# A change to a kernel

A Trainium2 kernel in Tile for eight cores. Each change is traced through the code before it is run; then its result is given, and at the end why.

## The inputs

From the reference program:

~~~python
kernel_name = 'mk_adaln_d1_jaxref_r4_a8c630'
_drawn_inputs = setup_float32
def setup_float32(seed: int=0):
    np.random.seed(seed)
    _w = jnp.asarray
    def _L0_attn_setup():
        import jax, jax.numpy as jnp
        import numpy as np
        B, S, DIM = (2, 512, 256)
        H, DH = (16, 64)
        WIN = 128
        key = jax.random.key(0)
        k1, k2, k3 = jax.random.split(key, 3)
        x = jax.random.normal(k1, (B, S, DIM), dtype=jnp.float32)
        Wqkv = jax.random.normal(k2, (DIM, 3 * H * DH), dtype=jnp.float32) * DIM ** (-0.5)
        Wout = jax.random.normal(k3, (H * DH, DIM), dtype=jnp.float32) * (H * DH) ** (-0.5)
        return {'x': x, 'Wqkv': Wqkv, 'Wout': Wout}
    _L0_attn_in = _L0_attn_setup()
    def _L0_ffn_setup():
        import math
        import jax, jax.numpy as jnp
        import numpy as np
        B, L, D, FF, E, K = (4, 512, 256, 1024, 8, 2)
        CAPACITY_FACTOR = 1.25
        T = B * L
        CAP = math.ceil(CAPACITY_FACTOR * T * K / E)
        key = jax.random.key(0)
        ks = jax.random.split(key, 7)
        return {'h': jax.random.normal(ks[0], (B, L, D), dtype=jnp.float32), 'gate_w': 0.02 * jax.random.normal(ks[1], (E, D), dtype=jnp.float32), 'gate_b': jnp.zeros((E,), dtype=jnp.float32), 'W1': 0.02 * jax.random.normal(ks[2], (E, D, FF), dtype=jnp.float32), 'b1': jnp.zeros((E, FF), dtype=jnp.float32), 'W2': 0.02 * jax.random.normal(ks[3], (E, FF, D), dtype=jnp.float32), 'b2': jnp.zeros((E, D), dtype=jnp.float32)}
    _L0_ffn_in = _L0_ffn_setup()
    _L0_c = _w((lambda *s: np.random.randn(*s).astype(np.float32) * 0.05)(2, 256))
    _L0_wmod = _w((lambda *s: np.random.randn(*s).astype(np.float32) * 0.05)(256, 6 * 256) * 256 ** (-0.5))
    _d = {'L0_attn_x': _L0_attn_in['x'], 'L0_attn_Wqkv': _L0_attn_in['Wqkv'], 'L0_attn_Wout': _L0_attn_in['Wout'], 'L0_ffn_gate_w': _L0_ffn_in['gate_w'], 'L0_ffn_gate_b': _L0_ffn_in['gate_b'], 'L0_ffn_W1': _L0_ffn_in['W1'], 'L0_ffn_b1': _L0_ffn_in['b1'], 'L0_ffn_W2': _L0_ffn_in['W2'], 'L0_ffn_b2': _L0_ffn_in['b2'], 'L0_c': _L0_c, 'L0_wmod': _L0_wmod}
    _x0 = _d['L0_attn_x']
    _d['L0_attn_x'] = jax.random.normal(jax.random.fold_in(jax.random.key(0), 1), (2, 2048, 256), dtype=_x0.dtype)
    del _x0
    return _d
def setup_float32(seed=0):
    import zlib
    import numpy as np
    out = dict(_drawn_inputs(seed))
    spreads = {'L0_ffn_gate_b': (0.0, 0.8), 'L0_ffn_b1': (0.0, 0.8), 'L0_ffn_b2': (0.0, 0.8)}
    factors = {'L0_ffn_gate_w': 5.811, 'L0_ffn_W1': 7.522, 'L0_ffn_W2': 6.024}
    for name, (base, spread) in spreads.items():
        noise = np.random.default_rng([zlib.crc32(name.encode()), seed]).standard_normal(out[name].shape)
        drawn = base * np.exp(spread * noise) if base else spread * noise
        out[name] = jnp.asarray(drawn.astype(out[name].dtype))
    for name, factor in factors.items():
        out[name] = (out[name] * factor).astype(out[name].dtype)
    return out
def setup_inputs():
    return {k: jnp.asarray(v).astype(jnp.bfloat16) for k, v in setup_float32(0).items()}
~~~

## The kernel

This version passes the check below. Parts that the changes do not touch are left out, as marked.

~~~python
import concourse.bass as bass
import concourse.tile as tile
from concourse import mybir
BF = mybir.dt.bfloat16
HF = mybir.dt.float16
F32 = mybir.dt.float32
U32 = mybir.dt.uint32
I32 = mybir.dt.int32
ACTF = mybir.ActivationFunctionType
ALU = mybir.AluOpType
# ... lines 11 to 16 stand in the diff
        "L0_c": ("core_a", None),
    }
def kernel(tc, ins, outs):
    nc = tc.nc
    x = ins["L0_attn_x"]
    Wqkv, Wout = ins["L0_attn_Wqkv"], ins["L0_attn_Wout"]
# ... lines 23 to 28 left out
    with tc.sbuf_pool(name="const", bufs=1) as cp, tc.sbuf_pool(name="work", bufs=2) as wp, \
            tc.psum_pool(name="ps", bufs=1) as pp:
        bufs = {"s": 3, "a": 4, "acc": 1}
        def psum(tag, shape, dt, name):
            return pp.tile(shape, dt, name=name, tag=tag, bufs=bufs[tag])
# ... lines 34 to 50 left out
        wout_sb = cp.tile([128, 8, 256], BF, name="wout_sb")
# ... lines 52 to 58 left out
        b2n = cp.tile([128, 256], BF, name="b2n")
        nc.gpsimd.memset(b2n[:], 0.0)
        nc.sync.dma_start(out=b2n[0:8, :], in_=b2[:, :])
        w1_sb = cp.tile([128, 8, 2, 1024], BF, name="w1_sb")
        w2_sb = cp.tile([128, 8, 8, 256], BF, name="w2_sb")
# ... lines 64 to 79 left out
        nc.gpsimd.affine_select(out=ident[:], in_=ones_f[:], compare_op=ALU.is_equal, fill=0.0, base=0,
                                pattern=[[-1, 128]], channel_multiplier=1)
        ones_b = cp.tile([128, 128], BF, name="ones_b")
        nc.vector.memset(ones_b[:], 1.0)
        tri_b = cp.tile([128, 128], BF, name="tri_b")
        nc.gpsimd.affine_select(out=tri_b[:], in_=ones_b[:], compare_op=ALU.is_ge, fill=0.0, base=0,
                                pattern=[[1, 128]], channel_multiplier=-1)
        iota8 = cp.tile([128, 8], F32, name="iota8")
# ... lines 88 to 95 stand in the diff
        nc.vector.memset(ptab[:, 0:1], 0.0)
        nc.vector.memset(ptab[:, 4:5], 0.0)
        flag = cp.tile([128, 1], F32, name="flag")
        nc.vector.tensor_copy(flag[:], ptab[:, bass.ds(pid_v, 1)])
        lt_i = cp.tile([128, 8, 8], F32, name="lt_i")
# ... lines 101 to 104 left out
        nc.vector.tensor_copy(ltm[:], lt_i[:].rearrange("p j r -> p (j r)")[:, bass.ds(pid_v * 8, 8)])
        fmask = cp.tile([128, 1], F32, name="fmask")
        nc.vector.tensor_scalar(out=fmask[:], in0=flag[:], scalar1=-1.0, scalar2=1e30, op0=ALU.add, op1=ALU.mult)
        one_c = cp.tile([128, 1], F32, name="one_c")
        nc.vector.memset(one_c[:], 1.0)
        zero8 = cp.tile([128, 8], F32, name="zero8")
# ... lines 111 to 115 left out
        ident_b = cp.tile([128, 128], BF, name="ident_b")
# ... lines 117 to 143 left out
        def gate(g, m):
            shape = list(m.shape)
# ... lines 146 to 157 left out
        h_n = cp.tile([128, 5, 256], HF, name="h_n")
        hT = cp.tile([128, 2, 640], HF, name="hT")
# ... lines 160 to 164 left out
        def ln1(blocks, between=lambda: None):
            n = len(blocks)
            lo, hi = min(blocks), max(blocks) + 1
# ... lines 168 to 182 left out
            nc.scalar.activation(out=h_n[:, last, :], in_=x_sb[:, last, :], func=ACTF.Identity, scale=rs1[:, last - lo:last - lo + 1],
                                 bias=nmr[:, 0:1])
            i0, i1 = lo, hi
            for k in range(2):
# ... lines 187 to 190 left out
                dst, src = hT[:, k, i0 * 128:i1 * 128], tp[:, 0:(i1 - i0) * 128]
# ... lines 192 to 204 left out
        def emit(g, n=1000):
            for _ in range(n):
                if next(g, "end") == "end":
                    return
# ... lines 209 to 213 left out
        v_sb = cp.tile([128, 5, 16, 65], HF, name="v_sb")
# ... lines 215 to 217 left out
        def v_half(j, hf):
            yield "psum"
            ps = psum(side[0], [128, 512], F32, "vps")
# ... lines 221 to 225 left out
            src = ps[:].rearrange("p (h d) -> p h d", d=64)
# ... lines 227 to 235 left out
        def qk_pair(hf, p):
            q0 = 256 * hf
            ps = psum("a", [128, 512], F32, "qps")
# ... lines 239 to 243 left out
            ps = psum("a", [128, 512], F32, "kps")
# ... lines 245 to 249 left out
        def attn_scores(hf, p):
            pss = [psum("s", [128, 512], F32, "sps%d" % h) for h in range(2)]
# ... lines 252 to 260 left out
            for b in range(2):
                sgn = 1 if b == 0 else -1
                nc.gpsimd.affine_select(out=pt[:, :, :, b, :], in_=pt[:, :, :, b, :], compare_op=ALU.is_ge, fill=0.0,
                                        base=(-1 if b == 0 else 0), pattern=[[0, 2], [0, 2], [-sgn, 128]],
                                        channel_multiplier=sgn)
# ... lines 266 to 291 left out
        def sums_in_range(hf):
            rec = rec_all[:, hf].rearrange("p a b c -> p (a b c)")
            cl = wp.tile([128, 32], F32, name="cl", bufs=1)
            nc.vector.tensor_scalar(out=cl[:], in0=rec, scalar1=1.0 / 32768.0, scalar2=64.0, op0=ALU.max, op1=ALU.min)
            yield
            eq = wp.tile([128, 32], F32, name="eq", bufs=1)
            nc.vector.tensor_tensor(out=eq[:], in0=cl[:], in1=rec, op=ALU.is_equal)
            yield "psum"
            ps = psum("a", [1, 32], F32, "okp")
            nc.tensor.matmul(ps[:], lhsT=one_c[:], rhs=eq[:], start=True, stop=True)
            yield
            ok = wp.tile([1, 1], I32, name="ok")
            nc.vector.tensor_reduce(out=ok[:], in_=ps[:], op=ALU.min, axis=AX.X)
            yield
            oks[hf] = nc.values_load_multi_w_load_instructions(ok[0:1, 0:1], min_val=0, max_val=128,
                                                               skip_runtime_bounds_check_because="a count of 128 rows")[1][0]
        def attend_safe(hf, acc):
# ... lines 309 to 319 left out
            with tc.For_i(0, 8) as p:
# ... lines 321 to 324 left out
                for i in range(2):
# ... lines 326 to 335 left out
                    for base, sgn in ((-1, 1), (128, -1)):
                        nc.gpsimd.affine_select(out=s3, in_=s3, compare_op=ALU.is_ge, fill=-1e30, base=base,
                                                pattern=[[0, 2], [sgn, 256]], channel_multiplier=-sgn)
# ... lines 339 to 362 left out
        b1f = cp.tile([128, 8, 8], F32, name="b1f")
# ... lines 364 to 387 left out
        def prep_gb():
            yield "psum"
            gp = psum(side[0], [128, 512], F32, "gp")
            mod_rows(gp, 0, 5)
            yield
            yield from gate(gb_b[:], gp[:, 0:256])
        def prep_gate():
# ... lines 395 to 398 left out
            ps = psum(side[0], [128, 256], BF, "gwp")
# ... lines 400 to 423 left out
        h2b = cp.tile([128, 4, 256], BF, name="h2b")
        lg = cp.tile([128, 4, 8], F32, name="lg")
        def post(hf, acc):
# ... lines 427 to 463 left out
        def modulate(i, on_dve):
            hm_ = wp.tile([128, 256], F32, name="hmod", bufs=2)
            if on_dve:
                nc.vector.scalar_tensor_tensor(out=hm_[:], in0=x1[:, i, :], scalar=mv2[:, i, 0:1], in1=cbR[:], op0=ALU.subtract, op1=ALU.mult)
                yield
                nc.vector.scalar_tensor_tensor(out=h2b[:, i, :], in0=hm_[:], scalar=rs2[:, i:i + 1], in1=sbR[:], op0=ALU.mult, op1=ALU.add)
            else:
                nc.scalar.activation(out=hm_[:], in_=x1[:, i, :], func=ACTF.Identity, scale=rs2[:, i:i + 1], bias=mb2[:, i:i + 1])
                yield
                nc.gpsimd.tensor_tensor(out=hm_[:], in0=hm_[:], in1=cbR[:], op=ALU.mult)
                yield
                nc.gpsimd.tensor_tensor(out=h2b[:, i, :], in0=hm_[:], in1=sbR[:], op=ALU.add)
            yield
        m8 = cp.tile([128, 4, 8], F32, name="m8")
        ix = cp.tile([128, 4, 8], U32, name="ix")
        oh = cp.tile([128, 4, 3, 8], BF, name="oh")
        slot = cp.tile([128, 4, 2], F32, name="slot")
# ... lines 481 to 486 stand in the diff
            bl = slice(2 * hf, 2 * hf + 2)
            for i in range(2 * hf, 2 * hf + 2):
                nc.vector.max(out=m8[:, i, :], in_=lg[:, i, :])
            yield
            for i in range(2 * hf, 2 * hf + 2):
                nc.vector.max_index(out=ix[:, i, :], in_max=m8[:, i, :], in_values=lg[:, i, :])
            yield
            nc.vector.tensor_tensor(out=oh[:, bl, 0:2, :], in0=ix[:, bl, 0:2].unsqueeze(3).to_broadcast([128, 2, 2, 8]),
                                    in1=iota8[:].unsqueeze(1).unsqueeze(1).to_broadcast([128, 2, 2, 8]), op=ALU.is_equal)
            yield
            nc.vector.tensor_tensor(out=oh[:, bl, 2, :], in0=oh[:, bl, 0, :], in1=oh[:, bl, 1, :], op=ALU.add)
            yield "psum"
            ps = psum("a", [128, 512], F32, "cps")
            f = lambda i: oh[:, 2 * hf + i].rearrange("p c e -> p (c e)")
            nc.tensor.matmul(ps[:, 48:72], lhsT=ones_b[:], rhs=f(0), start=True, stop=False)
            nc.tensor.matmul(ps[:, 48:72], lhsT=ones_b[:], rhs=f(1), start=False, stop=True)
            nc.tensor.matmul(ps[:, 0:24], lhsT=tri_b[:], rhs=f(0), start=True, stop=True)
            nc.tensor.matmul(ps[:, 24:48], lhsT=ones_b[:], rhs=f(0), start=True, stop=False)
            nc.tensor.matmul(ps[:, 24:48], lhsT=tri_b[:], rhs=f(1), start=False, stop=True)
            yield
            cc = cc_[hf]
# ... lines 508 to 524 stand in the diff
            yield
            sl2 = wp.tile([128, 2, 2, 8], F32, name="sl2")
            nc.vector.tensor_tensor(out=sl2[:], in0=sl[:].unsqueeze(2).to_broadcast([128, 2, 2, 8]), in1=oh[:, bl, 0:2, :], op=ALU.mult)
            yield
            nc.vector.tensor_reduce(out=slot[:, bl, :], in_=sl2[:], op=ALU.add, axis=AX.X)
            yield
        def probs():
            ex = wp.tile([128, 4, 8], F32, name="ex", bufs=1)
            nc.vector.tensor_tensor(out=ex[:], in0=m8[:], in1=m8[:, :, 0:1].to_broadcast([128, 4, 8]), op=ALU.subtract)
            yield
            nc.scalar.activation(out=ex[:], in_=ex[:], func=ACTF.Exp)
            yield
            yield
            se = wp.tile([128, 4, 1], F32, name="se", bufs=1)
            nc.vector.tensor_reduce(out=se[:], in_=ex[:], op=ALU.add, axis=AX.X)
            yield
            nc.vector.reciprocal(out=se[:], in_=se[:])
            yield
            nc.vector.tensor_tensor(out=prb[:], in0=ex[:, :, 0:2], in1=se[:].to_broadcast([128, 4, 2]), op=ALU.mult)
            yield
        ybT = [cp.tile([128, 2, 768], BF, name="ybT%d" % h) for h in range(2)]
        ytiles = []
        engs = {"pe": (nc.tensor, ENG.PE), "act": (nc.scalar, ENG.Activation), "dve": (nc.vector, ENG.DVE)}
        one_i = cp.tile([1, 2], I32, name="one_i")
        nc.vector.memset(one_i[:], 1)
        nc.vector.memset(one_i[:, 1:2], 256)
        why = "constants, or counts and bases of 256 tokens"
        consts = {key: nc.values_load_multi_w_load_instructions(one_i[0:1, :], engines=[et], min_val=1, max_val=256,
                                                                skip_runtime_bounds_check_because=why)[1]
                  for key, (_, et) in engs.items()}
        def y_psum(tag):
# ... lines 556 to 563 stand in the diff
            if waiting and not psum_ok:
                return
            waiting.clear()
            while chain:
                try:
                    if next(chain[0]):
                        waiting.append(1)
# ... lines 571 to 678 stand in the diff
            cnt2 = cp.tile([128, 16], F32, name="cnt2")
            nc.vector.tensor_tensor(out=cnt2[:], in0=cc_[0][:, 2, 0:16], in1=cc_[1][:, 2, 0:16], op=ALU.add)
            with tc.collective(replica_groups=[list(range(8))], shared_outs=[every[:]], sems=1) as cc:
                (recv,) = cc.sems
                inc = cc.remote_dma_broadcast_einops(every[:], cnt2[:], remote_sem=recv, repeat="R p f -> S p R f")
                cc.wait_inc(recv, inc, acquire=[every[:]])
            yield
        def keep_weights():
            base = cp.tile([128, 16], F32, name="base")
            ev2 = cp.tile([128, 16, 8], F32, name="ev2")
            nc.vector.tensor_tensor(out=ev2[:], in0=every[:].rearrange("p r f -> p f r"),
                                    in1=ltm[:].unsqueeze(1).to_broadcast([128, 16, 8]), op=ALU.mult)
# ... lines 691 to 694 left out
            nc.vector.tensor_tensor(out=base1[:], in0=base[:], in1=cc_[0][:, 2, 0:16], op=ALU.add)
            pos = cp.tile([128, 4, 16], F32, name="pos")
            for hf, b in ((0, base), (1, base1)):
                nc.vector.tensor_tensor(out=pos[:, 2 * hf:2 * hf + 2, :], in0=cc_[hf][:, 0:2, 0:16],
                                        in1=b[:].unsqueeze(1).to_broadcast([128, 2, 16]), op=ALU.add)
                yield
            nc.vector.scalar_tensor_tensor(out=pos[:], in0=pos[:], scalar=CAP, in1=oh[:, :, 0:2, :].rearrange("p i c e -> p i (c e)"),
                                           op0=ALU.is_le, op1=ALU.mult)
            yield
            nc.vector.tensor_reduce(out=cw[:], in_=pos[:].rearrange("p i (c e) -> p i c e", c=2), op=ALU.add, axis=AX.X)
            yield
# ... lines 706 to 712 stand in the diff
            ohs_ = late["ohs"]
            for i in range(2):
                for ch in range(2):
                    nc.gpsimd.tensor_scalar(out=ohs_[:, hf, i, ch, :], in0=iotaS[:], scalar1=slot[:, 2 * hf + i, ch:ch + 1], scalar2=None,
                                            op0=ALU.is_equal)
                    yield
        def diagonals(hf):
            if hf == 0:
                late["diag"] = wp.tile([128, 4, 2, 128], BF, name="diag", tag="ohw", bufs=1)
            diag = late["diag"]
            for i in range(2):
                for ch in range(2):
                    b = 2 * hf + i
                    nc.vector.tensor_scalar(out=diag[:, b, ch, :], in0=ident_b[:], scalar1=cw[:, b, ch:ch + 1], scalar2=None, op0=ALU.mult)
                yield
        def weights(hf):
            ohs_, diag = late["ohs"], late["diag"]
            for j in range(2):
                wps = psum("a", [128, 2, 256], F32, "wps")
                for s in range(2):
                    for i in range(2):
                        for ch in range(2):
                            q = 2 * j + s
                            nc.tensor.matmul(wps[:, s, i * 128:(i + 1) * 128], lhsT=ohs_[:, hf, i, ch, q * 128:(q + 1) * 128],
                                             rhs=diag[:, 2 * hf + i, ch, :], start=(ch == 0), stop=(ch == 1))
                    yield
                nc.scalar.copy(out=ohT[hf][:, 2 * j:2 * j + 2, :], in_=wps[:])
                yield
        res = [cp.tile([128, 2, 256], BF, name="res%d" % h) for h in range(2)]
        def combine(hf):
            yb = wp.tile([128, 4, 256], BF, name="yb", bufs=1)
            for j in range(2):
                yt = psum("a", [128, 2, 256], BF, "ytp")
                for s in range(2):
                    for k in range(2):
                        q = 2 * j + s
                        nc.tensor.transpose(yt[:, s, k * 128:(k + 1) * 128], ybT[hf][:, k, q * 128:(q + 1) * 128], ident_b[:])
                yield
                nc.vector.tensor_tensor(out=yb[:, 2 * j:2 * j + 2, :], in0=yt[:], in1=gb_b[:].unsqueeze(1).to_broadcast([128, 2, 256]), op=ALU.mult)
                yield
            yield
            for i in range(2):
                ps = psum("a", [128, 256], F32, "fps")
                for s in range(4):
                    nc.tensor.matmul(ps[:], lhsT=ohT[hf][:, s, i * 128:(i + 1) * 128], rhs=yb[:, s, :], start=(s == 0), stop=(s == 3))
                yield
                yield
                nc.vector.tensor_tensor(out=res[hf][:, i, :], in0=ps[:], in1=x1[:, 2 * hf + i, :], op=ALU.add)
                yield
        of = out[:, :, :].rearrange("b s d -> (b s) d").rearrange("(r i p) d -> p r i d", r=8, p=128)
        def send(hf, work=()):
            fin = cp.tile([128, 2, 8, 256], BF, name="fin%d" % hf, tag="wqkv_sb" if hf == 0 else "kq")
            with tc.collective(replica_groups=[list(range(8))], shared_outs=[fin[:, 0], fin[:, 1]], sems=2) as cc:
                for w in work:
                    emit(w)
                incs = [cc.remote_dma_broadcast_einops(fin[:, i], res[hf][:, i, :], remote_sem=cc.sems[i], repeat="R p f -> S p R f")
                        for i in range(2)]
                for i in range(2):
                    cc.wait_inc(cc.sems[i], incs[i], acquire=[fin[:, i]])
            for i in range(2):
                nc.sync.dma_start(out=of[:, :, 2 * hf + i, :], in_=fin[:, i])
        for j in (1, 2, 0):
            for h in range(2):
                emit(v_half(j, h))
        seq = [(hf, p) for hf in range(2) for p in range(8)]
        pts, os_, oTs, accs = {}, {}, {}, {}
        N = len(seq)
        def at(t, n, mid=lambda: None):
            ns = [n] * 4 if isinstance(n, int) else list(n)
            def rest(psum_ok=False):
                for _ in range(ns.pop(0)):
                    fill(psum_ok or t >= 9 or side[0] == "acc")
            def project(u):
                hf, p = seq[u]
                if p == 0:
                    accs[hf] = psum("acc", [128, 2, 256], F32, "acc")
                attn_proj(p, oTs.pop(u), accs[hf])
            if t + 1 < N:
                qk_pair(*seq[t + 1])
                if t == 11:
                    while chain:
                        fill()
                    project(7)
                    with tc.If(oks[0] < 128, preferred_fallthrough_block=True):
                        attend_safe(0, accs[0])
                    chain.extend([post(0, accs[0]), routing(0)])
                rest(True)
            if t - 2 in pts:
                os_[t - 2] = attn_av(*seq[t - 2], pts.pop(t - 2))
                rest()
            if t < N:
                pts[t] = attn_scores(*seq[t])
                rest()
            mid()
            if t - 3 in os_:
                oTs[t - 3] = attn_tr(*seq[t - 3], os_.pop(t - 3))
# ... lines 809 to 815 stand in the diff
        for t in range(9):
            if t == 4:
                side[0] = "a"
            at(t, 1 if t < 6 else 2)
            if 2 <= t:
                nc.gpsimd.tensor_tensor(out=woutg[:, t - 2, :], in0=wout_sb[:, t - 2, :], in1=ga_b[:], op=ALU.mult)
        nc.gpsimd.tensor_tensor(out=woutg[:, 7, :], in0=wout_sb[:, 7, :], in1=ga_b[:], op=ALU.mult)
        while chain:
            fill()
        chain.append(sums_in_range(0))
        at(9, (0, 0, 0, 1))
        at(10, (1, 1, 1, 0))
        at(11, (2, 0, 1, 3))
        m0, m1 = modulate(0, False), modulate(1, True)
        at(12, (1, 1, 0, 2))
        emit(m1, 1)
        at(13, (2, 1, 1, 1), lambda: emit(m0, 2))
        at(14, (1, 1, 1, 1), lambda: emit(m0))
        at(15, (0, 0, 0), lambda: (emit(m1), ex.load(0), ex.pick(0), ex.pick(1)))
        while chain:
            fill()
        ex.gather(0)
        y_psum("a")
        at(16, 0)
        ex.pick(2)
# ... lines 841 to 881 stand in the diff
~~~

## The check

Each version is built for the chip and then run in the instruction-level simulator with its race detector on. The run must end, and the outputs must be finite and agree with the reference within bounds. A version can fail by a data race, a semaphore race, a deadlock, NaN or inf, wrong values, a read of memory that it has not written, or a refusal by the build. The simulator fills memory that was never written with NaN and refuses most reads of bytes that still belong to an earlier tile. Tile gives a tile its slot at its first write; tiles of one tag take their slots in the order in which the code first writes them, while other ready work may be reordered; a deadlock over slots is found when the kernel is built.

## Change 1, to the kernel above

~~~diff
--- before.py
+++ after.py
@@ -11,6 +11,7 @@
 AX = mybir.AxisListType
 ENG = mybir.EngineType
 CAP = 640.0
+E0 = 4
 def input_shard_spec():
     return {
         "L0_attn_x": ("core_a", None, None),
@@ -88,8 +89,8 @@
         nc.gpsimd.iota(iota8[:], pattern=[[1, 8]], base=0, channel_multiplier=0, allow_small_or_imprecise_dtypes=True)
         iotaS = cp.tile([128, 512], HF, name="iotaS")
         nc.gpsimd.iota(iotaS[:], pattern=[[1, 512]], base=1, channel_multiplier=0, allow_small_or_imprecise_dtypes=True)
-        iota1 = cp.tile([128, 256], HF, name="iota1")
-        nc.gpsimd.iota(iota1[:], pattern=[[1, 256]], base=1, channel_multiplier=0, allow_small_or_imprecise_dtypes=True)
+        iota1 = cp.tile([128, 512], HF, name="iota1")
+        nc.gpsimd.iota(iota1[:], pattern=[[1, 512]], base=1, channel_multiplier=0, allow_small_or_imprecise_dtypes=True)
         nc.gpsimd.memset(b1n[64:128, :], 0.0)
         ptab = cp.tile([128, 8], F32, name="ptab")
         nc.vector.memset(ptab[:], 1.0)
@@ -481,6 +482,9 @@
         prb = cp.tile([128, 4, 2], F32, name="prb")
         cc_ = [cp.tile([128, 3, 24], F32, name="cc%d" % h) for h in range(2)]
         nb = [cp.tile([128, 2, 8], I32, name="nb%d" % h) for h in range(2)]
+        n0m = cp.tile([128, 8], F32, name="n0m")
+        nc.vector.memset(n0m[:], 0.0)
+        n0i = cp.tile([128, 8], I32, name="n0i")
         incs = {}
         done = set()
         def routing(hf):
@@ -508,17 +512,31 @@
             nc.vector.tensor_copy(cc[:].rearrange("p i f -> p (i f)"), ps[:, 0:72])
             yield
             n_e = cc[:, 2, 16:24]
-            nc.vector.tensor_scalar(out=nb[hf][:, 0, :], in0=n_e, scalar1=1.0, scalar2=None, op0=ALU.max)
             inc = incs[hf] = wp.tile([128, 8], F32, name="inc")
-            nc.vector.tensor_tensor_scan(out=inc[:], data0=n_e, data1=zero8[:], initial=0.0, op0=ALU.add, op1=ALU.add)
-            yield
-            nc.vector.tensor_tensor(out=nb[hf][:, 1, :], in0=inc[:], in1=n_e, op=ALU.subtract)
-            done.add(hf)
+            if hf == 0:
+                nc.vector.tensor_scalar(out=nb[0][:, 0, :], in0=n_e, scalar1=1.0, scalar2=None, op0=ALU.max)
+                nc.vector.tensor_tensor_scan(out=inc[:], data0=n_e, data1=zero8[:], initial=0.0, op0=ALU.add, op1=ALU.add)
+                yield
+                nc.vector.tensor_tensor(out=nb[0][:, 1, :], in0=inc[:], in1=n_e, op=ALU.subtract)
+                yield
+                nc.vector.tensor_copy(n0m[:, E0:8], n_e[:, E0:8])
+                nc.vector.tensor_copy(n0i[:], n_e)
+            else:
+                nr = wp.tile([128, 8], F32, name="nr", bufs=1)
+                m = 8 - E0
+                nc.vector.tensor_copy(nr[:, 0:m], n_e[:, E0:8])
+                nc.vector.tensor_copy(nr[:, m:8], n_e[:, 0:E0])
+                nc.vector.scalar_tensor_tensor(out=nb[1][:, 0, :], in0=n_e, scalar=1.0, in1=n0m[:], op0=ALU.max, op1=ALU.add)
+                yield
+                nc.vector.tensor_tensor_scan(out=inc[:], data0=nr[:], data1=zero8[:], initial=0.0, op0=ALU.add, op1=ALU.add)
+                nc.vector.tensor_tensor(out=nb[1][:, 1, E0:8], in0=inc[:, 0:m], in1=nr[:, 0:m], op=ALU.subtract)
+                nc.vector.tensor_tensor(out=nb[1][:, 1, 0:E0], in0=inc[:, m:8], in1=nr[:, m:8], op=ALU.subtract)
+                done.add(1)
             yield
         def places(hf):
             bl = slice(2 * hf, 2 * hf + 2)
             cc, inc = cc_[hf], incs[hf]
-            nc.vector.tensor_tensor(out=inc[:], in0=inc[:], in1=cc[:, 2, 16:24], op=ALU.subtract)
+            nc.vector.tensor_copy(inc[:], nb[hf][:, 1, :])
             yield
             sl = wp.tile([128, 2, 8], F32, name="sl")
             nc.vector.tensor_tensor(out=sl[:], in0=cc[:, 0:2, 16:24], in1=inc[:].unsqueeze(1).to_broadcast([128, 2, 8]), op=ALU.add)
@@ -556,8 +574,6 @@
             y = psum(tag, [128, 2, 256], F32, "y_" + tag)
             nc.tensor.matmul(y[:].rearrange("p a b -> p (a b)"), lhsT=wz[:, 0:128], rhs=wz[:], start=True, stop=True)
             ytiles.append(y)
-        def ytile(e):
-            return ytiles[0 if e % 2 == 0 or e == 1 else 1]
         chain = []
         waiting = []
         def fill(psum_ok=True):
@@ -571,108 +587,181 @@
                     return
                 except StopIteration:
                     chain.pop(0)
+        late = {}
+        jobs = [(0, e) for e in range(E0)] + [(2, e) for e in range(E0, 8)] + [(1, e) for e in range(E0)]
+        G = len(jobs)
         class Experts:
             def __init__(self, rates):
                 self.rates = rates
                 self.shp, self.ns, self.base, self.posr = {}, {}, {}, {}
                 self.ohe, self.xg, self.hm = {}, {}, {}
             def load(self, hf):
-                self.posr[hf] = wp.tile([128, 2, 8], F32, name="posr")
-                nc.vector.tensor_tensor(out=self.posr[hf][:], in0=cc_[hf][:, 0:2, 16:24], in1=oh[:, 2 * hf:2 * hf + 2, 2, :], op=ALU.mult)
-                ld = lambda r, et, lo, hi: nc.values_load_multi_w_load_instructions(
-                    nb[hf][0:1, r, :], engines=[et], min_val=lo, max_val=hi, skip_runtime_bounds_check_because=why)[1]
-                self.ns[hf] = {key: ld(0, engs[key][1], 1, 256) for key in ("dve", "pe", "act")}
-                self.base[hf] = ld(1, ENG.Activation, 0, 512)
-            def pick(self, e):
+                self.posr[hf] = wp.tile([128, 2, 8], F32, name="posr%d" % hf, bufs=1)
+                oh2 = oh[:, 2 * hf:2 * hf + 2, 2, :]
+                if hf == 0:
+                    nc.vector.tensor_tensor(out=self.posr[0][:], in0=cc_[0][:, 0:2, 16:24], in1=oh2, op=ALU.mult)
+                else:
+                    p1 = wp.tile([128, 2, 8], F32, name="posq", bufs=1)
+                    nc.vector.tensor_tensor(out=p1[:], in0=cc_[1][:, 0:2, 16:24], in1=n0m[:].unsqueeze(1).to_broadcast([128, 2, 8]), op=ALU.add)
+                    nc.vector.tensor_tensor(out=self.posr[1][:], in0=p1[:], in1=oh2, op=ALU.mult)
+                ld = lambda ap, et, lo, hi: nc.values_load_multi_w_load_instructions(
+                    ap, engines=[et], min_val=lo, max_val=hi, skip_runtime_bounds_check_because=why)[1]
+                es = slice(0, E0 if hf == 0 else 8)
+                self.ns[hf] = {key: ld(nb[hf][0:1, 0, es], engs[key][1], 1, 512) for key in ("dve", "pe", "act")}
+                self.base[hf] = ld(nb[hf][0:1, 1, :], ENG.Activation, 0, 512)
+                if hf == 1:
+                    self.n0 = ld(n0i[0:1, E0:8], ENG.Activation, 0, 256)
+            def pick(self, g):
+                hf, e = jobs[g]
+                both = hf == 2
+                src = self.ns[min(hf, 1)]
                 for key in ("dve", "pe", "act"):
                     eng = engs[key][0]
                     one, step = consts[key]
-                    n = self.ns[e // 8][key][e % 8]
-                    r = (e % 4) * 2
-                    self.shp[key, e] = eng.shape_register(r)
-                    if key == "act":
-                        eng.move_shape([self.shp[key, e]], [[(one, n)]])
+                    n = src[key][e]
+                    r = (g % 4) * 2
+                    self.shp[key, g] = eng.shape_register(r)
+                    if key == "act" or (both and key == "dve"):
+                        eng.move_shape([self.shp[key, g]], [[(one, n)]])
                     elif key == "pe":
-                        self.shp["pe0", e] = eng.shape_register(r + 1)
-                        eng.move_shape([self.shp[key, e], self.shp["pe0", e]], [[(one, n)], [(0, n)]])
+                        self.shp["pe0", g] = eng.shape_register(r + 1)
+                        eng.move_shape([self.shp[key, g], self.shp["pe0", g]], [[(one, n)], [(0, n)]])
                     else:
-                        self.shp["dve2", e] = eng.shape_register(r + 1)
-                        eng.move_shape([self.shp[key, e], self.shp["dve2", e]], [[(one, n)], [(step, 2), (one, n)]])
-                sdve = self.shp["dve", e]
-                self.ohe[e] = []
-                for i in range(2):
-                    o = wp.tile([128, 256], BF, name="ohe%d" % i, bufs=3)
-                    nc.vector.tensor_scalar(out=o[:].shape_from_register(sdve), in0=iota1[:].shape_from_register(sdve),
-                                            scalar1=self.posr[e // 8][:, i, e % 8:e % 8 + 1], scalar2=None, op0=ALU.is_equal)
-                    self.ohe[e].append(o)
-            def gather(self, e):
-                hf, spe = e // 8, self.shp["pe", e]
-                ps = psum("a", [128, 2, 256], F32, "xps")
-                ohe = self.ohe.pop(e)
+                        self.shp["dve2", g] = eng.shape_register(r + 1)
+                        eng.move_shape([self.shp[key, g], self.shp["dve2", g]], [[(one, n)], [(step, 2), (one, n)]])
+                sdve = self.shp["dve", g]
+                self.ohe[g] = []
+                for b in ((0, 1), (2, 3), (0, 1, 2, 3))[hf]:
+                    wide = 512 if both else 256
+                    if both:
+                        tag = "h_n" if b < 2 else "hT"
+                        if tag not in late:
+                            late[tag] = cp.tile([128, 2, 512], BF, name="ohm" + tag, tag=tag)
+                        o = late[tag][:, b % 2, :] if g % 2 == 0 else wp.tile([128, 512], BF, name="ohm%d" % b, bufs=1)[:]
+                    else:
+                        o = wp.tile([128, 256], BF, name="ohe%d" % (b % 2), bufs=3)[:]
+                    nc.vector.tensor_scalar(out=o.shape_from_register(sdve), in0=iota1[:, 0:wide].shape_from_register(sdve),
+                                            scalar1=self.posr[b // 2][:, b % 2, e:e + 1], scalar2=None, op0=ALU.is_equal)
+                    self.ohe[g].append((b, o))
+            def gather(self, g):
+                hf, e = jobs[g]
+                spe = self.shp["pe", g]
+                ohe = self.ohe.pop(g)
+                both = hf == 2
+                if both:
+                    if "xgm" not in late:
+                        late["xgm"] = cp.tile([128, 2, 2, 512], BF, name="xgm", tag="wout_sb")
+                    xg = late["xgm"][:, g % 2]
+                    pss = [psum(tag, [128, 512], F32, "xps")[:] for tag in ("a", "acc")]
+                else:
+                    xg = wp.tile([128, 2, 256], BF, name="xg", bufs=3)
+                    ps = psum("a", [128, 2, 256], F32, "xps")
+                    pss = [ps[:, 0, :], ps[:, 1, :]]
                 for k in range(2):
-                    for i in range(2):
-                        nc.tensor.matmul(ps[:, k, :].shape_from_register(spe), lhsT=h2b[:, 2 * hf + i, k * 128:(k + 1) * 128],
-                                         rhs=ohe[i][:].shape_from_register(spe), start=(i == 0), stop=(i == 1))
-                xg = wp.tile([128, 2, 256], BF, name="xg", bufs=3)
-                s2 = self.shp["dve2", e]
-                nc.vector.tensor_copy(xg[:].shape_from_register(s2), ps[:].shape_from_register(s2))
-                self.xg[e] = xg
-            def mm1(self, e, f0):
-                spe, sact, sdve2 = self.shp["pe", e], self.shp["act", e], self.shp["dve2", e]
-                xg = self.xg[e]
-                hm = self.hm.setdefault(e, [])
+                    for i, (b, o) in enumerate(ohe):
+                        nc.tensor.matmul(pss[k].shape_from_register(spe), lhsT=h2b[:, b, k * 128:(k + 1) * 128],
+                                         rhs=o.shape_from_register(spe), start=(i == 0), stop=(i == len(ohe) - 1))
+                if both:
+                    sd, sa_ = self.shp["dve", g], self.shp["act", g]
+                    nc.vector.tensor_copy(xg[:, 0, :].shape_from_register(sd), pss[0].shape_from_register(sd))
+                    nc.scalar.activation(out=xg[:, 1, :].shape_from_register(sa_), in_=pss[1].shape_from_register(sa_), func=ACTF.Identity)
+                else:
+                    s2 = self.shp["dve2", g]
+                    nc.vector.tensor_copy(xg[:].shape_from_register(s2), ps[:].shape_from_register(s2))
+                self.xg[g] = xg
+            def rest(self, g, i):
+                for _ in range(self.rates[jobs[g][0]][i]):
+                    fill()
+            def mm1(self, g, f0):
+                hf, e = jobs[g]
+                spe, sact = self.shp["pe", g], self.shp["act", g]
+                xg = self.xg[g]
+                hm = self.hm.setdefault(g, [])
+                if hf == 2:
+                    sd = self.shp["dve", g]
+                    for f in range(f0, f0 + 4):
+                        on_act = f % 2 == 0
+                        o = psum("s" if on_act else "a", [128, 512], F32, "hps")
+                        for k in range(2):
+                            nc.tensor.matmul(o[:].shape_from_register(spe), lhsT=w1_sb[:, e, k, f * 128:(f + 1) * 128],
+                                             rhs=xg[:, k, :].shape_from_register(spe), start=(k == 0), stop=(k == 1))
+                        if on_act:
+                            m = wp.tile([128, 512], BF, name="hw%d" % f, tag="hm%d" % f, bufs=2)
+                        else:
+                            if "hv" not in late:
+                                late["hv"] = cp.tile([128, 2, 4, 512], BF, name="hv", tag="v_sb")
+                            m = late["hv"][:, g % 2, f // 2, :]
+                        if on_act:
+                            nc.scalar.activation(out=m[:].shape_from_register(sact), in_=o[:].shape_from_register(sact),
+                                                 func=ACTF.Relu, bias=b1f[:, e, f:f + 1])
+                        else:
+                            nc.vector.tensor_scalar(out=m.shape_from_register(sd), in0=o[:].shape_from_register(sd),
+                                                    scalar1=b1f[:, e, f:f + 1], scalar2=0.0, op0=ALU.add, op1=ALU.max)
+                            self.rest(g, f // 2 % 2)
+                        hm.append(m[:] if on_act else m)
+                    return
+                sdve2 = self.shp["dve2", g]
                 for f in (f0, f0 + 2):
                     on_act = f == f0
                     o = psum("s" if on_act else "a", [128, 2, 256], F32, "hps")
                     for j in range(2):
                         for k in range(2):
-                            nc.tensor.matmul(o[:, j, :].shape_from_register(spe), lhsT=w1_sb[:, e % 8, k, (f + j) * 128:(f + j + 1) * 128],
+                            nc.tensor.matmul(o[:, j, :].shape_from_register(spe), lhsT=w1_sb[:, e, k, (f + j) * 128:(f + j + 1) * 128],
                                              rhs=xg[:, k, :].shape_from_register(spe), start=(k == 0), stop=(k == 1 and on_act))
                         if not on_act:
-                            c0 = e % 8 * 8 + f + j
+                            c0 = e * 8 + f + j
                             nc.tensor.matmul(o[:, j, :].shape_from_register(spe), lhsT=b1n[:],
-                                             rhs=ident_b[:, c0:c0 + 1].to_broadcast([128, 256]).shape_from_register(self.shp["pe0", e]),
+                                             rhs=ident_b[:, c0:c0 + 1].to_broadcast([128, 256]).shape_from_register(self.shp["pe0", g]),
                                              start=False, stop=True)
                     m = wp.tile([128, 2, 256], BF, name="hm%d" % f, bufs=2)
                     if on_act:
                         for j in range(2):
                             nc.scalar.activation(out=m[:, j, :].shape_from_register(sact), in_=o[:, j, :].shape_from_register(sact),
-                                                 func=ACTF.Relu, bias=b1f[:, e % 8, f + j:f + j + 1])
-                        for _ in range(self.rates[e // 8][0]):
-                            fill()
+                                                 func=ACTF.Relu, bias=b1f[:, e, f + j:f + j + 1])
                     else:
                         nc.vector.tensor_scalar(out=m[:].shape_from_register(sdve2), in0=o[:].shape_from_register(sdve2),
                                                 scalar1=0.0, scalar2=None, op0=ALU.max)
-                        for _ in range(self.rates[e // 8][1]):
-                            fill()
+                    self.rest(g, 0 if on_act else 1)
                     hm += [m[:, 0, :], m[:, 1, :]]
-            def mm2(self, e, k):
-                spe, hm = self.shp["pe", e], self.hm[e]
+            def y(self, g, k):
+                if jobs[g][0] == 2:
+                    return ytiles[k][:].rearrange("p a b -> p (a b)")
+                return ytiles[g % 2][:, k, :]
+            def mm2(self, g, k):
+                e = jobs[g][1]
+                spe, hm, y = self.shp["pe", g], self.hm[g], self.y(g, k)
                 for f in range(8):
-                    nc.tensor.matmul(ytile(e)[:, k, :].shape_from_register(spe), lhsT=w2_sb[:, e % 8, f, k * 128:(k + 1) * 128],
+                    nc.tensor.matmul(y.shape_from_register(spe), lhsT=w2_sb[:, e, f, k * 128:(k + 1) * 128],
                                      rhs=hm[f].shape_from_register(spe), start=(f == 0), stop=False)
-                nc.tensor.matmul(ytile(e)[:, k, :].shape_from_register(spe), lhsT=b2n[:, k * 128:(k + 1) * 128],
-                                 rhs=ident_b[:, e % 8:e % 8 + 1].to_broadcast([128, 256]).shape_from_register(self.shp["pe0", e]),
+                nc.tensor.matmul(y.shape_from_register(spe), lhsT=b2n[:, k * 128:(k + 1) * 128],
+                                 rhs=ident_b[:, e:e + 1].to_broadcast([128, y.shape[1]]).shape_from_register(self.shp["pe0", g]),
                                  start=False, stop=True)
-            def store(self, e):
-                nc.scalar.copy(out=ybT[e // 8][:, :, bass.ds(self.base[e // 8][e % 8], 256)], in_=ytile(e)[:])
-            def step(self, e, mid=()):
-                if e + 2 < 16:
-                    self.pick(e + 2)
-                if e + 1 < 16:
-                    self.gather(e + 1)
-                if e < 16:
-                    self.mm1(e, 0)
+            def store(self, g, k):
+                hf, e = jobs[g]
+                if hf == 2:
+                    y = self.y(g, k)
+                    nc.scalar.copy(out=ybT[0][:, k, bass.ds(self.base[0][e], 256)], in_=y[:, 0:256])
+                    nc.scalar.copy(out=ybT[1][:, k, bass.ds(self.base[1][e], 256)], in_=y[:, bass.ds(self.n0[e - E0], 256)])
+                elif k == 1:
+                    nc.scalar.copy(out=ybT[hf][:, :, bass.ds(self.base[hf][e], 256)], in_=ytiles[g % 2][:])
+            def step(self, g, mid=(), pick=True):
+                if g + 2 < G and pick:
+                    self.pick(g + 2)
+                if g + 1 < G:
+                    self.gather(g + 1)
+                if g < G:
+                    self.mm1(g, 0)
                 for m in mid:
                     m()
-                if 0 <= e - 2:
-                    self.store(e - 2)
-                if 0 <= e - 1:
-                    self.mm2(e - 1, 0)
-                if e < 16:
-                    self.mm1(e, 4)
-                if 0 <= e - 1:
-                    self.mm2(e - 1, 1)
+                if 0 <= g - 2:
+                    self.store(g - 2, 1)
+                if 0 <= g - 1:
+                    self.mm2(g - 1, 0)
+                if g < G:
+                    self.mm1(g, 4)
+                if 0 <= g - 1:
+                    self.store(g - 1, 0)
+                    self.mm2(g - 1, 1)
         every = cp.tile([128, 8, 16], F32, name="every")
         cw = cp.tile([128, 4, 2], F32, name="cw")
         def exchange_counts():
@@ -706,7 +795,6 @@
             nc.vector.tensor_tensor(out=cw[:], in0=cw[:], in1=prb[:], op=ALU.mult)
             yield
         ohT = [cp.tile([128, 4, 256], BF, name="ohT%d" % h) for h in range(2)]
-        late = {}
         def slots(hf):
             if hf == 0:
                 late["ohs"] = cp.tile([128, 2, 2, 2, 512], BF, name="ohs", tag="kT")
@@ -809,7 +897,7 @@
             if t - 4 in oTs:
                 project(t - 4)
             rest(True)
-        ex = Experts(((1, 2), (1, 1)))
+        ex = Experts(((2, 2), (1, 1), (1, 1)))
         qk_pair(0, 0)
         side[0] = "acc"
         chain.extend([prep_ga(), ln1((3, 4)), v_half(3, 0), v_half(3, 1), v_half(4, 0), v_half(4, 1), prep_gate(), prep_sb()])
@@ -841,41 +929,48 @@
         ex.gather(1)
         ex.mm1(0, 0)
         at(17, 0)
-        chain.append(sums_in_range(1))
+        g1 = sums_in_range(1)
+        emit(g1, 2)
         ex.mm1(0, 4)
+        emit(g1, 1)
         at(18, 0)
+        emit(g1, 1)
         def guard():
+            at(19, 0)
+            emit(g1)
             with tc.If(oks[1] < 128, preferred_fallthrough_block=True):
                 attend_safe(1, accs[1])
-            p1 = post(1, accs[1])
-            emit(p1, 1)
-            chain.extend([p1, routing(1), modulate(2, False), modulate(3, False), places(0), places(1), probs(), exchange_counts(),
-                          slots(0), slots(1), prep_gb()])
-        ex.step(1, [lambda: at(19, 0)])
-        while chain:
+            chain.extend([post(1, accs[1]), routing(1), modulate(2, True), modulate(3, True)])
             fill()
-        ex.step(2, [guard])
-        ex.step(3)
-        y_psum("acc")
-        for g in range(4, 6):
-            ex.step(g)
+            fill()
+        ex.step(1, [guard])
+        y_psum("a")
+        ex.step(2, pick=False)
         while 1 not in done:
             fill()
         ex.load(1)
-        ex.step(6)
-        ex.step(7)
+        while chain:
+            fill()
+        ex.pick(4)
+        chain.extend([places(0), places(1), probs(), exchange_counts(), slots(0), slots(1), prep_gb()])
+        ex.step(3)
+        for g in range(4, 7):
+            ex.step(g)
         while chain:
             fill()
         chain.extend([keep_weights(), diagonals(0), weights(0)])
+        ex.step(7)
         ex.step(8)
+        while chain:
+            fill()
         ex.step(9)
         chain.extend([combine(0), diagonals(1), weights(1)])
-        for g in range(10, 17):
+        for g in range(10, G + 1):
             ex.step(g)
-            if g == 14:
+            if g == 11:
                 send(0)
         while chain:
             fill()
-        ex.store(15)
+        ex.store(G - 1, 1)
         send(1, [combine(1)])
         order.__exit__(None, None, None)
~~~

### Trace

1. The hunks in order.
   - `E0 = 4` is new.
   - `iota1` grows from 256 to 512 HF columns.
   - `n0m` (F32) and `n0i` (I32) are new [128, 8] tiles.
   - `routing` gets one branch per half. Half 1 uses the rotated order 4..7, 0..3. `places` now takes bases from `nb`.
   - `ytile` goes; `late` moves up; `jobs` has 4 + 4 + 4 entries, so `G = 12`.
   - `Experts` gets 512-wide merged jobs, which use tags `h_n`, `hT`, `wout_sb`, `v_sb`, `hm%d` and PSUM tags "a", "acc", "s".
   - `store` takes `k`; `rates` gets three pairs.
   - The driver is reordered: the second `y_psum` is on "a", `guard` runs in step 1, and `send(0)` comes at `g == 11`.

2. Routing, half 0. `nb[0][:, 1, :]` is the inclusive scan minus `n_e`. `n0m[:, 0:4]` stays 0 from its memset, and columns 4..7 receive `n_e`. `n0i` receives all eight counts before `load(1)` reads `n0i[0:1, E0:8]`. Every read here has an earlier write.

3. Routing, half 1. `nr` is counts 4..7 followed by 0..3, and the scan runs over that. Columns 4..7 of `nb[1][:, 1]` come from `inc[:, 0:4]`, and columns 0..3 from `inc[:, 4:8]`. `nb[1][:, 0]` is max(n1, 1) + n0m, at most 512, matching `ld(..., 1, 512)`. Job order for half 1 is 4..7 (merged), then 0..3, so each 256-wide store's tail is overwritten by the next. The largest base, 512, plus 256 is 768, the width of `ybT`.

4. Do merged positions agree with the merged store? `posr[1]` adds `n0m` and is masked by `oh2`, so half-1 tokens occupy columns n0+1 onward in iota's count. The store reads `y[:, 0:256]` for half 0 and `y[:, bass.ds(n0, 256)]` for half 1; 256 + 256 = 512 stays inside the bank. Columns past the count were given a value by the `wz` matmul over all 512.

5. Y tiles across the change of layout. Step 5 issues `store(3, 1)` (reads `ytiles[1]`), `mm2(4, 0)` (writes `ytiles[0]`), `store(4, 0)`, `mm2(4, 1)` (writes `ytiles[1]`). Job 2 left `ytiles[0]` in step 4. On the way back, step 9 issues `store(7, 1)`, then `mm2(8, 0)` into `ytiles[0]`, which `store(7, 0)` read in step 8. Job 9 reaches `ytiles[1]` only in step 10. Nothing is overwritten before its store.

6. Accumulation groups: the PSUM page of the Trainium skill states that a `first_mm` matmul clears the written bits of its whole bank × quadrants, not the data. In a split job, `mm2(g, 0)` ends with `stop=True` before `mm2(g, 1)` starts in the same bank, so no open group is cut. The merged xps tiles lie in separate banks, "a" and "acc", each at most 512 fp32.

7. Could two "a" slots deadlock? The two y tiles keep two of four. `fill` advances only `chain[0]`; `weights` and `combine` each hold one "a" tile across yields. In `mm1` every hps is consumed before `self.rest`, and the merged gather takes one "a". One for the chain and one for the main line fit. The body of `post` is left out, so its own count cannot be checked here.

8. Reused SBUF. `ohm` is 2×512×2 = 2048 bytes in tags holding 2560; `xgm` is 4096 bytes against `wout_sb`'s 8×256×2 = 4096; `hv` is 8192 against `v_sb`'s 10400. All are first written at or after `pick(4)`, later in the code than `guard`. The SBUF total cannot be formed from the printed lines.

9. Picks: 0, 1 at `at(15)`, 2 after `at(16)`, 3 in step 1, 4 explicitly after `load(1)`, 5 in step 3 and so on to 11 in step 9. Step 2 skips its pick. Shape slots (g % 4)·2 reach at most 7. `g1` issues two parts, then one, then one, then the last inside `guard`, so `oks[1]` is set before the `tc.If`.

10. `send(0)` has moved. Is `combine(0)` fully issued by then? Before step 9, `while chain: fill()` empties the chain. After step 9 comes `chain.extend([combine(0), diagonals(1), weights(1)])`, so `combine(0)` starts fresh in step 10.
   - Jobs 10 and 11 are `(1, 2)` and `(1, 3)`, so `self.rates[1] = (1, 1)`.
   - A non-merged `mm1` loops over two f values, with one fill each; `step` calls it twice. That makes 4 fills per step.
   - Steps 10 and 11 give 8 fills. `fill` returns after one successful `next`.

11. The generator, one `next` at a time:
   - 1: j=0 transposes; 2: `yb[:, 0:2]`.
   - 3: j=1 transposes; 4: `yb[:, 2:4]`.
   - 5: the bare yield.
   - 6: i=0 matmuls; 7: bare yield; 8: the add into `res[0][:, 0]`.
   - 9: i=1 matmuls; 10: bare yield; 11: the add into `res[0][:, 1]`.

   After 8 fills only `res[0][:, 0, :]` has a writer.

12. What does `send(0)` do then? `work=()` issues nothing. Its list runs `cc.remote_dma_broadcast_einops(fin[:, i], res[hf][:, i, :], ...)` for i = 0 and 1. The i=1 broadcast reads `res[0][:, 1, :]`, whose only writer is issued later, in the trailing `while chain: fill()`. Tile derives dependencies from the trace order, so that add is a write after the read and cannot feed it. The old loop ran steps 10 to 14 before the send: 5×4 = 20 fills, above 11.

13. Could other data stand there? `res0` is a `cp` tile with its own name and no shared tag in the printed lines, so those bytes have never been written and hold the simulator's NaN fill. They would go on through `fin[:, 1]` to the output blocks `of[:, :, 1, :]`.

14. The remainder: `combine(0)` itself reads `ybT[0]` after `store(7, 1)` in step 9, and `ohT[0]` after the flush before step 9. `send(1, [combine(1)])` runs its generator to the end before its broadcasts. Only the half-0 send is early.

15. Weighing: no certain earlier fault appears in the printed lines; SBUF space and `post`'s slots stay open. The send of `res[0][:, 1, :]` three generator steps too early is fixed in trace order and independent of schedule. The forecast is a read of memory never written, with NaN in the output as its consequence if the read itself is let through.

Verdict before the run: it reads memory that it has not written, or goes out of bounds (chance of passing: 4 in 100).

### Result

The version read memory that it had not written, or went out of bounds.

~~~text
concourse.bass_interp.WorkerFailure: Worker process crashed during simulation: 1 (exit code 1), 2 (exit code 1), 4 (exit code 1), 5 (exit code 1), 6 (exit code 1), 7 (exit code 1)
Worker 1 raised RuntimeError: Attempt to read data for sbuf tensor res0_325 (id: 84) accessed memory that's uninitialized
(The other workers' errors are in this exception's `raised`, and on stderr.)
~~~

## Trying a fix

Steps 10 to 13 found this: the message's `res0_325` is `res[0]`, whose slice `res[0][:, 1, :]` gets its only add at the 11th `next` of `combine(0)`, against 8 before `send(0)` at `g == 11`. The repair must issue the remaining three parts before that send.

~~~diff
--- before.py
+++ after.py
@@ -965,8 +965,10 @@
             fill()
         ex.step(9)
-        chain.extend([combine(0), diagonals(1), weights(1)])
+        c0 = combine(0)
+        chain.extend([c0, diagonals(1), weights(1)])
         for g in range(10, G + 1):
             ex.step(g)
             if g == 11:
+                emit(c0)
                 send(0)
         while chain:
~~~

`emit(c0)` runs the generator to its end, so both adds into `res[0]` precede both broadcasts. The next `fill` meets a finished generator, pops it and goes on to `diagonals(1)`. No hps is pending, so `combine(0)` needs one of the two "a" slots that the y tiles leave. No tile is added. `combine(1)` follows all stores and the flush of `weights(1)`. What remains is a race or wrong values in the merged jobs, hidden by the first fault. Chance of passing: 88 in 100.

The patched version passed the check.

The pass confirms that finishing `combine(0)` before `send(0)` cures the read, and that no further fault shows in this check; the patched version was not run on a chip. It adds no wait beyond the one the data needs. The last three parts of `combine(0)` are issued together after step 11 instead of by later fills. `send(1, [combine(1)])` already finishes its generator, so no other printed send needs mending.

## Why change 1 failed

The rule comes from the code and the settled way in which dependencies are traced: a generator's instructions exist only once it is advanced, and a read cannot depend on a write traced later.

Before the change, `send(0)` stood after step 14. From the point where `keep_weights` was queued, steps 8 to 14 gave 28 fills, against 24 printed yields up to the second add.

A chip would be harmed: stale SBUF bytes would go out as block 1 of each core's rows.

The trace in hindsight. The forecast was right, and steps 10 to 13 decided it. One incomplete comparison stands in step 12: "20 fills, above 11". The old chain was not emptied before `combine(0)` was queued, so those 20 fills also served any backlog. Counted from `keep_weights`, 28 fills met 24 printed yields (5 + 2 + 6 + 11), plus any in left-out lines. The patched version's pass settles step 7's doubt about `post` and step 8's about SBUF space, as far as the build and simulator go.

To carry over. When loop steps are cut or a send is moved in a kernel whose producers are generators advanced by counted fills, count the fills before the consumer against the yields up to its last write, including any backlog, or force completion there.
